# Keeping the per-batch residual and normalised tiles in rotating SBUF buffers instead of spilling them to a DRAM scratch

A Trainium2 kernel in raw Bass, reviewed for correctness before it was run.

## The reference

~~~python
import numpy as np
import jax
import jax.numpy as jnp
def _softmax(x, axis=-1):
    return jax.nn.softmax(x, axis=axis)
def _gelu(x):
    return jax.nn.gelu(x, approximate=True)
def _silu(x):
    return jax.nn.silu(x)
def _sigmoid(x):
    return jax.nn.sigmoid(x)
def _layernorm(x, axis=-1, eps=1e-05):
    m = jnp.mean(x, axis=axis, keepdims=True)
    v = jnp.var(x, axis=axis, keepdims=True)
    return (x - m) / jnp.sqrt(v + eps)
def _scatter_add(tgt, idx, src, axis=0):
    return tgt.at[idx].add(src)
def _segment_sum(src, seg, n):
    return jax.ops.segment_sum(src, seg, n)
kernel_name = 'mk_flamingo_gated_d1_seqx_r4_fad4f6'
def setup_inputs(seed: int=0):
    np.random.seed(seed)
    _w = jnp.asarray
    def _rec_inputs():
        import jax
        import jax.numpy as jnp
        _rk = jax.random.key(seed)
        x = -0.0002928 + 1 * jax.random.normal(jax.random.fold_in(_rk, 1), (8, 512, 256), jnp.float32)
        _lenS = 512 - jax.random.randint(jax.random.fold_in(_rk, 7), (8,), 0, max(1, 512 // 4) + 1, jnp.int32)
        _lenS2 = 512 - jax.random.randint(jax.random.fold_in(_rk, 8), (8,), 0, max(1, 512 // 4) + 1, jnp.int32)
        _ctx_1024P = jax.random.normal(jax.random.fold_in(_rk, 11), (8, 16, 256), jnp.float32)
        _ctx_1024c = jax.random.dirichlet(jax.random.fold_in(_rk, 511), 0.3 * jnp.ones((16,), jnp.float32), (8, 512))
        _ctx_1024t = jnp.einsum('bsk,bkd->bsd', _ctx_1024c, _ctx_1024P)
        _ctx_1024t = _ctx_1024t * jax.lax.rsqrt(jnp.mean(jnp.square(_ctx_1024t)) + 1e-12) * 0.953939
        ctx_1024 = -1.39393e-06 + 0.999914 * (_ctx_1024t + 0.3 * jax.random.normal(jax.random.fold_in(_rk, 611), (8, 512, 256), jnp.float32))
        _g = jax.random.normal(jax.random.fold_in(_rk, 9001), (2, 1), jnp.float32)
        _g = jnp.sign(_g) * jnp.maximum(jnp.abs(_g), 1.0) + (_g == 0) * 1.0
        g_xattn = _g[0]
        g_ffn = _g[1]
        return (x, ctx_1024, g_xattn, g_ffn)
    x, ctx_1024, g_xattn, g_ffn = _rec_inputs()
    def _L0_xattn_setup():
        import jax, jax.numpy as jnp
        import numpy as np
        NUM_HEADS = 16
        key = jax.random.key(seed)
        kq, kk, kv = jax.random.split(key, 3)
        B, S, DIM = (2, 512, 256)
        q = jax.random.normal(kq, (B, S, DIM), dtype=jnp.float32)
        k = jax.random.normal(kk, (B, S, DIM), dtype=jnp.float32)
        v = jax.random.normal(kv, (B, S, DIM), dtype=jnp.float32)
        return {'q': q, 'k': k, 'v': v}
    _L0_xattn_all = _L0_xattn_setup()
    _L0_xattn_in = {k: v for k, v in _L0_xattn_all.items() if k in ()}
    del _L0_xattn_all
    def _L0_ffn_setup():
        import jax, jax.numpy as jnp
        import numpy as np
        EMBED = 256
        HEADS = 16
        HEAD_DIM = EMBED // HEADS
        NUM_EXPERTS = 8
        TOP_K = 2
        HIDDEN = (int(2 * (4 * EMBED) / 3) + 63) // 64 * 64
        SEQ = 512
        BATCH = 2
        ROPE_BASE = 10000.0
        EPS = 1e-06
        def _rope_tables(seq_len, dim):
            inv_freq = 1.0 / ROPE_BASE ** (np.arange(0, dim, 2, dtype=np.float32) / dim)
            t = np.arange(seq_len, dtype=np.float32)
            freqs = np.einsum('i,j->ij', t, inv_freq)
            emb = np.concatenate([freqs, freqs], axis=-1)
            return (jnp.asarray(np.cos(emb)), jnp.asarray(np.sin(emb)))
        def _rotate_half(x):
            x1, x2 = jnp.split(x, 2, axis=-1)
            return jnp.concatenate([-x2, x1], axis=-1)
        def _rmsnorm(x, w):
            return x * jax.lax.rsqrt(jnp.mean(x * x, axis=-1, keepdims=True) + EPS) * w
        def _attention(x, wq, wk, wv, wo):
            B, S, _ = x.shape
            q = (x @ wq).reshape(B, S, HEADS, HEAD_DIM).transpose(0, 2, 1, 3)
            k = (x @ wk).reshape(B, S, HEADS, HEAD_DIM).transpose(0, 2, 1, 3)
            v = (x @ wv).reshape(B, S, HEADS, HEAD_DIM).transpose(0, 2, 1, 3)
            cos, sin = _rope_tables(S, HEAD_DIM)
            cos = cos[None, None]
            sin = sin[None, None]
            q = q * cos + _rotate_half(q) * sin
            k = k * cos + _rotate_half(k) * sin
            scale = HEAD_DIM ** (-0.5)
            scores = jnp.einsum('bhqd,bhkd->bhqk', q, k) * scale
            causal = jnp.triu(jnp.ones((S, S), bool), k=1)
            scores = jnp.where(causal, -jnp.inf, scores)
            attn = jax.nn.softmax(scores, axis=-1)
            out = jnp.einsum('bhqk,bhkd->bhqd', attn, v)
            out = out.transpose(0, 2, 1, 3).reshape(B, S, EMBED)
            return out @ wo
        def _moe(x, w_router, wg, wu, wd):
            B, S, E = x.shape
            xf = x.reshape(-1, E)
            logits = xf @ w_router
            probs = jax.nn.softmax(logits, axis=-1)
            topw, topi = jax.lax.top_k(probs, TOP_K)
            topw = topw / jnp.sum(topw, axis=-1, keepdims=True)
            combine = jnp.sum(jax.nn.one_hot(topi, NUM_EXPERTS, dtype=xf.dtype) * topw[..., None], axis=1)
            g = jax.nn.silu(jnp.einsum('td,xdh->txh', xf, wg))
            u = jnp.einsum('td,xdh->txh', xf, wu)
            eo = jnp.einsum('txh,xhd->txd', g * u, wd)
            out = jnp.einsum('txd,tx->td', eo, combine)
            return out.reshape(B, S, E)
        key = jax.random.key(seed)
        ks = jax.random.split(key, 12)
        s = 0.02
        return {'x': jax.random.normal(ks[0], (BATCH, SEQ, EMBED), jnp.float32), 'wq': jax.random.normal(ks[1], (EMBED, EMBED), jnp.float32) * s, 'wk': jax.random.normal(ks[2], (EMBED, EMBED), jnp.float32) * s, 'wv': jax.random.normal(ks[3], (EMBED, EMBED), jnp.float32) * s, 'wo': jax.random.normal(ks[4], (EMBED, EMBED), jnp.float32) * s, 'w_router': jax.random.normal(ks[5], (EMBED, NUM_EXPERTS), jnp.float32) * s, 'wg': jax.random.normal(ks[6], (NUM_EXPERTS, EMBED, HIDDEN), jnp.float32) * s, 'wu': jax.random.normal(ks[7], (NUM_EXPERTS, EMBED, HIDDEN), jnp.float32) * s, 'wd': jax.random.normal(ks[8], (NUM_EXPERTS, HIDDEN, EMBED), jnp.float32) * s, 'g1': jnp.ones((EMBED,), jnp.float32), 'g2': jnp.ones((EMBED,), jnp.float32)}
    _L0_ffn_all = _L0_ffn_setup()
    _L0_ffn_in = {k: v for k, v in _L0_ffn_all.items() if k in ('wq', 'wk', 'wv', 'wo', 'w_router', 'wg', 'wu', 'wd', 'g1', 'g2')}
    del _L0_ffn_all
    return {'x': x, 'ctx_1024': ctx_1024, 'g_xattn': g_xattn, 'g_ffn': g_ffn, 'L0_ffn_wq': _L0_ffn_in['wq'], 'L0_ffn_wk': _L0_ffn_in['wk'], 'L0_ffn_wv': _L0_ffn_in['wv'], 'L0_ffn_wo': _L0_ffn_in['wo'], 'L0_ffn_w_router': _L0_ffn_in['w_router'], 'L0_ffn_wg': _L0_ffn_in['wg'], 'L0_ffn_wu': _L0_ffn_in['wu'], 'L0_ffn_wd': _L0_ffn_in['wd'], 'L0_ffn_g1': _L0_ffn_in['g1'], 'L0_ffn_g2': _L0_ffn_in['g2']}
def reference(x, ctx_1024, g_xattn, g_ffn, L0_ffn_wq, L0_ffn_wk, L0_ffn_wv, L0_ffn_wo, L0_ffn_w_router, L0_ffn_wg, L0_ffn_wu, L0_ffn_wd, L0_ffn_g1, L0_ffn_g2):
    import jax
    import jax.numpy as jnp
    def _L0_xattn_ref(q, k, v):
        import jax, jax.numpy as jnp
        import numpy as np
        NUM_HEADS = 16
        B, S, dim = q.shape
        H = NUM_HEADS
        D = dim // H
        scale = D ** (-0.5)
        qh = q.reshape(B, S, H, D) * scale
        kh = k.reshape(B, S, H, D)
        vh = v.reshape(B, S, H, D)
        scores = jnp.einsum('bqhd,bkhd->bhqk', qh, kh)
        weights = jax.nn.softmax(scores, axis=-1)
        out = jnp.einsum('bhqk,bkhd->bqhd', weights, vh)
        return out.reshape(B, S, dim)
    def _L0_ffn_ref(x, wq, wk, wv, wo, w_router, wg, wu, wd, g1, g2):
        import jax, jax.numpy as jnp
        import numpy as np
        EMBED = 256
        HEADS = 16
        HEAD_DIM = EMBED // HEADS
        NUM_EXPERTS = 8
        TOP_K = 2
        HIDDEN = (int(2 * (4 * EMBED) / 3) + 63) // 64 * 64
        SEQ = 512
        BATCH = 2
        ROPE_BASE = 10000.0
        EPS = 1e-06
        def _rope_tables(seq_len, dim):
            inv_freq = 1.0 / ROPE_BASE ** (np.arange(0, dim, 2, dtype=np.float32) / dim)
            t = np.arange(seq_len, dtype=np.float32)
            freqs = np.einsum('i,j->ij', t, inv_freq)
            emb = np.concatenate([freqs, freqs], axis=-1)
            return (jnp.asarray(np.cos(emb)), jnp.asarray(np.sin(emb)))
        def _rotate_half(x):
            x1, x2 = jnp.split(x, 2, axis=-1)
            return jnp.concatenate([-x2, x1], axis=-1)
        def _rmsnorm(x, w):
            return x * jax.lax.rsqrt(jnp.mean(x * x, axis=-1, keepdims=True) + EPS) * w
        def _attention(x, wq, wk, wv, wo):
            B, S, _ = x.shape
            q = (x @ wq).reshape(B, S, HEADS, HEAD_DIM).transpose(0, 2, 1, 3)
            k = (x @ wk).reshape(B, S, HEADS, HEAD_DIM).transpose(0, 2, 1, 3)
            v = (x @ wv).reshape(B, S, HEADS, HEAD_DIM).transpose(0, 2, 1, 3)
            cos, sin = _rope_tables(S, HEAD_DIM)
            cos = cos[None, None]
            sin = sin[None, None]
            q = q * cos + _rotate_half(q) * sin
            k = k * cos + _rotate_half(k) * sin
            scale = HEAD_DIM ** (-0.5)
            scores = jnp.einsum('bhqd,bhkd->bhqk', q, k) * scale
            causal = jnp.triu(jnp.ones((S, S), bool), k=1)
            scores = jnp.where(causal, -jnp.inf, scores)
            attn = jax.nn.softmax(scores, axis=-1)
            out = jnp.einsum('bhqk,bhkd->bhqd', attn, v)
            out = out.transpose(0, 2, 1, 3).reshape(B, S, EMBED)
            return out @ wo
        def _moe(x, w_router, wg, wu, wd):
            B, S, E = x.shape
            xf = x.reshape(-1, E)
            logits = xf @ w_router
            probs = jax.nn.softmax(logits, axis=-1)
            topw, topi = jax.lax.top_k(probs, TOP_K)
            topw = topw / jnp.sum(topw, axis=-1, keepdims=True)
            combine = jnp.sum(jax.nn.one_hot(topi, NUM_EXPERTS, dtype=xf.dtype) * topw[..., None], axis=1)
            g = jax.nn.silu(jnp.einsum('td,xdh->txh', xf, wg))
            u = jnp.einsum('td,xdh->txh', xf, wu)
            eo = jnp.einsum('txh,xhd->txd', g * u, wd)
            out = jnp.einsum('txd,tx->td', eo, combine)
            return out.reshape(B, S, E)
        h = x + _attention(_rmsnorm(x, g1), wq, wk, wv, wo)
        y = h + _moe(_rmsnorm(h, g2), w_router, wg, wu, wd)
        return y
    x = x + jnp.tanh(g_xattn[0]) * _L0_xattn_ref(_layernorm(x, axis=-1), ctx_1024, ctx_1024)
    x = x + jnp.tanh(g_ffn[0]) * _L0_ffn_ref(_layernorm(x, axis=-1), L0_ffn_wq, L0_ffn_wk, L0_ffn_wv, L0_ffn_wo, L0_ffn_w_router, L0_ffn_wg, L0_ffn_wu, L0_ffn_wd, L0_ffn_g1, L0_ffn_g2)
    return x
_drawn_inputs = setup_inputs
def setup_inputs(seed=0):
    import zlib
    import numpy as np
    out = dict(_drawn_inputs(seed))
    spreads = {'L0_ffn_g1': (1.0, 0.6), 'L0_ffn_g2': (1.0, 0.2)}
    factors = {'L0_ffn_wq': 8.0, 'L0_ffn_wk': 8.0}
    for name, (base, spread) in spreads.items():
        noise = np.random.default_rng([zlib.crc32(name.encode()), seed]).standard_normal(out[name].shape)
        drawn = base * np.exp(spread * noise) if base else spread * noise
        out[name] = jnp.asarray(drawn.astype(out[name].dtype))
    for name, factor in factors.items():
        out[name] = (out[name] * factor).astype(out[name].dtype)
    return out
~~~

## The kernel before

This version passed the check below.

Parts that the change does not touch are left out, as marked.

~~~python
from contextlib import ExitStack
import numpy as np
import concourse.bass as bass
from concourse import mybir
ALU = mybir.AluOpType
ACT = mybir.ActivationFunctionType
AX = mybir.AxisListType
F32, BF16, F32R = mybir.dt.float32, mybir.dt.bfloat16, mybir.dt.float32r
I32, U32 = mybir.dt.int32, mybir.dt.uint32
P = 128
B, S, D = 8, 512, 256
H, DH = 16, 16
E, F = 8, 704
QT = S // P
DC = D // P
HG = 4
MAX_RING = 3
G = H // HG
KROWS = 6 * DH
STACK_LOADS = 6
NEGROWS = 3
DX = D + 2
T = B * S
NT = T // P
CAP = T + P
TILES = 2 * T // P + E - 1
SPARE = TILES - 2 * T // P
ROWS = E * CAP + SPARE * P
FH = F // 2
FC = (F + P - 1) // P
FP = FC * P
TAIL = F - (FC - 1) * P
OWNERS = 4
WG, WD = DC * F, FC * D
WALL = 2 * WG + WD
SCALE = float(DH) ** -0.5
MASKED = -3.0e38
LAST = B - 1
VALUES_AT = 1
# ... lines 40 to 74 left out
PIECES_AT = ((0,), (1,), (2,), (3,), (4,), (5,), (6, 7), ())
# ... lines 76 to 80 left out
AUX_USES = (("hn1", "own", DC), ("q", "own", DC), ("k", "own", DC), ("v", "own", DC), ("att", "past", DC), ("wo", "past", DC),
# ... lines 82 to 92 left out
AUX_TURN = aux_turns()
# ... lines 94 to 105 left out
def host_constants():
# ... lines 107 to 119 left out
    rope = np.stack([np.tile(np.cos(emb).T, (P // DH, 1)), np.tile((np.sin(emb) * sign).T, (P // DH, 1))], 1)
# ... lines 121 to 125 left out
def table_constants():
    return np.repeat(np.arange(TILES, dtype=np.float32), E)[None]
def flamingo_block(nc, x, ctx, g_xattn, g_ffn, wq, wk, wv, wo, w_router, wg, wu, wd, g1, g2, out):
    squares, rope, small = host_constants()
    c_squares = nc.inline_tensor(squares, "c_squares").ap()
    c_rope = nc.inline_tensor(rope, "c_rope").ap()
    c_small = nc.inline_tensor(small, "c_small").ap()
    c_table = nc.inline_tensor(table_constants(), "c_table").ap()
    pieces = [(w_, c * P, 1, n * WG + c * F, F) for n, w_ in enumerate((wg, wu)) for c in range(DC)]
    pieces += [(wd, k * P, 2, 2 * WG + k * D, 2 * D) for k in (0, 2)] + [(wd, k * P, 1, 2 * WG + k * D, D) for k in (4, 5)]
    def scratch(name, shape, dt=F32):
        return nc.dram_tensor(name, shape, dt, kind="Internal").ap()
    parts_d = {(a, o): scratch(f"parts_{a}_{o}", (B, 3, DH, H, S), BF16) for a in ("cross", "own") for o in "qk"}
    kept_d = scratch("kept", (B, 2, P, QT, D))
    rows_in = scratch("rows_in", (ROWS, DX))
    w_split = scratch("w_split", (E, P, 2, WALL))
    x_d = x.rearrange("b (t p) d -> b p t d", p=P)
    ctx_d = ctx.rearrange("b (t p) d -> b p t d", p=P)
    out_d = out.rearrange("b (t p) d -> b p t d", p=P)
    out_rows = out.rearrange("b s d -> (b s) d")
    outer = ExitStack()
    with outer:
        def sb(name, shape, dt=F32, stack=None):
            return (stack or outer).enter_context(nc.sbuf_tensor(name, list(shape), dt))
        def sem(name, stack=None):
            return (stack or outer).enter_context(nc.semaphore(name))
# ... lines 152 to 163 left out
        with ExitStack() as st:
# ... lines 165 to 169 left out
            rope_sb = s1("rope_sb", 2, S)
            w_sb = {n: s1("sb_" + n, DC, D) for n in ("wq", "wk", "wv", "wo")}
            wr_sb = s1("wr_sb", DC, E)
            gates_in = sb("gates_in", (1, 2), F32, st)
            half = s1("half", 2 * QT)
            q_stack = [s1(f"q_stack{g}", HG, S, dt=BF16) for g in range(G)]
            k_stack = [s1(f"k_stack{g}", HG, S, dt=BF16) for g in range(G)]
            probs = s1("probs", 2, HG, S)
            v_of = {"cross": s1("v_cross", QT, H, 32), "own": s1("v_own", QT, H, 32)}
            x_in, ctx_in = s1("x_in", QT, D), s1("ctx_in", QT, D)
            xq = s1("xq", QT, D)
            x1, xn, hn1 = s1("x1", QT, D), s1("xn", QT, D), s1("hn1", QT, D)
            att = {"cross": s1("att_cross", QT, D), "own": s1("att_own", QT, D)}
            hn1_t, flat_q, flat_k = s1("hn1_t", DC, S), s1("flat_q", DC, S), s1("flat_k", DC, S)
            turned, with_cos = s1("turned", DC, S), s1("with_cos", DC, S)
            rest = s1("rest", DC, S)
            parts = {"q": s1("parts_q", 3, DC, S, dt=BF16), "k": s1("parts_k", 3, DC, S, dt=BF16)}
            out_t = s1("out_t", S)
            own_t = s1("own_t", DC, S)
            kept = s1("kept_sb", 2, QT, D)
            h, hn2, base = s1("h", QT, D), s1("hn2", QT, DX), s1("base_sb", QT, D)
            hn2_t = own_t
            w_in, w_parts = s1("w_in", F), s1("w_parts", 2, F, dt=F32R)
            neg = s1("neg", 2, HG, QT)
            neg_rest = s1("neg_rest", 2, HG * QT)
            neg_parts = s1("neg_parts", 2, NEGROWS, HG * QT, dt=BF16)
            neg_rows = sb("neg_rows", (NEGROWS * HG * QT, P), BF16, st)
            recip = s1("recip", HG * QT)
            st_x, mv_x = s1("st_x", QT, 6), s1("mv_x", QT, 2)
            st_1, mv_1 = s1("st_1", QT, 6), s1("mv_1", QT, 2)
            r_x, r_1, r_h = s1("r_x", QT), s1("r_1", 2 * QT), s1("r_h", QT)
            tmp_r, less_mean = s1("tmp_r", QT), s1("less_mean", 2, QT)
            sq, ss = s1("sq", D), s1("ss", QT)
# ... lines 203 to 210 left out
            def bank(name, dt=F32, n=512):
                return st.enter_context(nc.psum_tensor(name, [P, n], dt))
            max_ps = [bank(f"max_ps{n}") for n in range(MAX_RING)]
            key_ps = [bank("key_ps0"), bank("key_ps1")]
            pv_ps, turn_ps = bank("pv_ps"), bank("turn_ps")
            aux = bank("aux")
            turn_b = turn_ps[:, :].bitcast(BF16)
            names = """ld_const ld_w ready_c ready_b ready_v gate_mm gate_act
                max_mm max_red neg_split neg_tr neg_ev neg_dma
                key_mm exp_done pv_mm out_ev post_tr post_norm post_rc
                x_ld ctx_ld xa_ld kept_ld kept_st base_st x_stat x_rstd x_norm v_cross aux_full aux_free
                x1_stat x1_rstd x1_norm dve pool xn_done
                rope_q rope_k rope_used x_parts c_parts oq_parts ok_parts x_st c_st oq_st ok_st
                h_sq h_rstd h_norm h_base gap_r gap_exp hot_r
                rank_r route scat w_in_ld w_part_st tab_ld pad_at pad""".split()
            m = {n: sem("s_" + n, st) for n in names}
            s_stack = [sem(f"s_stack{g}", st) for g in range(G)]
            class Chain:
                def __init__(self, eng, s):
                    self.eng, self.s, self.n = eng, s, 0
                def link(self, ins):
                    ins.then_inc(self.s, 1)
                    self.n += 1
                    self.eng.wait_ge(self.s, self.n)
            def aux_full(eng, name, b, c):
                eng.wait_ge(m["aux_full"], AUX_TURN[name, b, c] + 1)
            def aux_free(eng, name, b, c):
                if b >= 0:
                    eng.wait_ge(m["aux_free"], AUX_TURN[name, b, c] + 1)
            def aux_turn(eng, name, b, c):
                if AUX_TURN[name, b, c]:
                    eng.wait_ge(m["aux_free"], AUX_TURN[name, b, c])
            block = st.enter_context(nc.Block())
            @block.sync
            def _(sp):
                sp.dma_start(x_in[:, :, :], x_d[0]).then_inc(m["x_ld"], 16)
                sp.dma_start(ctx_in[:, :, :], ctx_d[0]).then_inc(m["ctx_ld"], 16)
                sp.dma_start(squares_sb[:, :, :], c_squares).then_inc(m["ld_const"], 16)
                sp.dma_start(ident[:, :], c_squares[:, 0, :]).then_inc(m["ld_const"], 16)
# ... lines 250 to 255 left out
                def load_x(step):
                    if step.ahead is None:
                        return
                    b = step.ahead
                    step.wait(sp, m["x_norm"], b)
                    sp.dma_start(x_in[:, :, :], x_d[b]).then_inc(m["x_ld"], 16)
                    if b:
                        aux_full(sp, "c", b - 1, DC - 1)
                    step.wait(sp, m["v_cross"], b)
                    sp.dma_start(ctx_in[:, :, :], ctx_d[b]).then_inc(m["ctx_ld"], 16)
                def load_stack(step, which, b, u, g):
                    step.wait(sp, m["key_mm"], (u - 1) * (16 * G) + (16 * g + 16))
# ... lines 268 to 281 left out
                    step.wait(sp, m[ready], b + 1)
                    for part in range(3):
                        for c in range(DC):
                            dst = parts_d[kind, o][b][part, :, c * 8:(c + 1) * 8, :]
                            sp.dma_start(dst.rearrange("d h t -> h d t"), parts[o][:, part, c, :]).then_inc(m[done], 16)
                def body(step):
                    cross, own, past, ahead = step.cross, step.own, step.past, step.ahead
                    if cross is not None:
                        load_stack(step, "cross", cross, step.u_cross, 1)
                    if own is not None:
                        step.wait(sp, m["xn_done"], own + 1)
                        sp.dma_start(kept_d[own, 0], x1[:, :, :]).then_inc(m["kept_st"], 16)
                        sp.dma_start(kept_d[own, 1], xn[:, :, :]).then_inc(m["kept_st"], 16)
                    load_x(step)
                    if cross is not None:
                        load_stack(step, "cross", cross, step.u_cross, 2)
                    if past is not None:
                        step.wait(sp, m["kept_st"], (past + 1) * 32)
                        step.wait(sp, m["h_base"], past)
                        for n in range(2):
                            sp.dma_start(kept[:, n, :, :], kept_d[past, n]).then_inc(m["kept_ld"], 16)
                    if cross is not None:
                        load_stack(step, "cross", cross, step.u_cross, 3)
                        step.wait(sp, m["kept_st"], cross * 32)
                        step.wait(sp, m["xn_done"], cross)
                        sp.dma_start(x1[:, :, :], x_d[cross]).then_inc(m["xa_ld"], 16)
                    if own is not None:
                        store_parts(step, "own", "q", own, "oq_parts", "oq_st")
                        store_parts(step, "own", "k", own, "ok_parts", "ok_st")
                        for g in range(G):
                            load_stack(step, "own", own, step.u_own, g)
                    if ahead is not None:
                        store_parts(step, "cross", "q", ahead, "x_parts", "x_st")
                        store_parts(step, "cross", "k", ahead, "c_parts", "c_st")
                        u_next = 0 if step.i == -2 else step.u_own + 1
                        load_stack(step, "cross", ahead, u_next, 0)
                    if past is not None:
                        step.wait(sp, m["h_base"], past + 1)
                        sp.dma_start(out_d[past], base[:, :, :]).then_inc(m["base_st"], 16)
                for name, w in (("wq", wq), ("wk", wk), ("wv", wv), ("wo", wo)):
                    sp.dma_start(w_sb[name][:, :, :], w.rearrange("(c p) n -> p c n", p=P)).then_inc(m["ld_w"], 16)
# ... lines 323 to 326 left out
                def sp_body(step):
                    if step.i == -2:
                        store_parts(step, "cross", "q", 0, "x_parts", "x_st")
                        store_parts(step, "cross", "k", 0, "c_parts", "c_st")
                        load_stack(step, "cross", 0, 0, 0)
                    else:
                        body(step)
                run_steps(sp, sp_body)
                sp.wait_ge(m["x1_norm"], B)
                sp.wait_ge(m["kept_st"], 32 * B)
                sp.dma_start(xn[0:1, :, :].rearrange("p t d -> p (t d)")[:, 0:TILES * E], c_table).then_inc(m["tab_ld"], 16)
                sp.wait_ge(m["pad_at"], 1)
                for e in range(E):
                    at = sp.value_load(pad_i[0:1, e:e + 1], min_val=0, max_val=ROWS - P)
                    sp.dma_start(rows_in[bass.ds(at, P), :], padding[:, :]).then_inc(m["pad"], 16)
                sp.wait_ge(m["pad"], 16 * E)
                sp.wait_ge(m["base_st"], 16 * B)
                sp.wait_ge(m["kept_st"], 32 * B)
                sp.wait_ge(m["ld_w"], 16 * (5 + SPARE))
            @block.tensor
            def _(pe):
                mm = nc.tensor.matmul
                tr = nc.tensor.transpose
                pe.wait_ge(m["ready_c"], 1)
                pe.wait_ge(m["ld_const"], 16 * 8)
                mm(aux[:, 0:2], squares_sb[0:1, 4, :], gates_in[0:1, 0:2], start=True, stop=True).then_inc(m["gate_mm"], 1)
                pe.wait_ge(m["gate_act"], 1)
# ... lines 354 to 386 left out
                def value_unit(step, unit, kt, hd):
# ... lines 388 to 391 left out
                    if kt == 0 and hd == 0:
                        step.wait(pe, m["out_ev"], n)
                        if g == 0:
                            if own:
                                aux_free(pe, "v", b, DC - 1)
                            else:
                                step.wait(pe, m["v_cross"], b + 1)
                    q0 = kt * P if own else 0
                    mm(pv_ps[32 * hd:32 * hd + 32, q0:S], v_of["own" if own else "cross"][:, kt, g * HG + hd, :],
# ... lines 401 to 423 left out
                def turn(name, b, c, src):
                    aux_turn(pe, name, b, c)
                    for t in range(QT):
                        r = tr(aux[:, t * P:(t + 1) * P], src[:, t, c * P:(c + 1) * P], ident[:, :])
                    r.then_inc(m["aux_full"], 1)
                def project(name, b, o, c, w, src):
                    if c == 0:
                        aux_turn(pe, name, b, o)
                    r = mm(aux[:, :], w[:, c, o * P:(o + 1) * P], src[:, c, :], start=(c == 0), stop=(c == DC - 1))
                    if c == DC - 1:
                        r.then_inc(m["aux_full"], 1)
                def project_rows(name, b, t, src, w):
                    if t % 2 == 0:
# ... lines 437 to 440 left out
                    if t % 2:
                        r.then_inc(m["aux_full"], 1)
                def extra(step, s, kt, hd):
                    own, past, ahead = step.own, step.past, step.ahead
# ... lines 445 to 473 left out
                    if ahead is not None:
                        for c, at in enumerate((72, 76)):
                            if u == at:
                                step.wait(pe, m["x_norm"], ahead + 1)
                                turn("x", ahead, c, xq)
                        for c, at in enumerate((80, 84)):
                            if u == at:
                                step.wait(pe, m["ctx_ld"], (ahead + 1) * 16)
                                turn("c", ahead, c, ctx_in)
                    if past is not None:
# ... lines 484 to 487 left out
                        if u == 99:
                            aux_free(pe, "hn2", past, DC - 1)
                            for t in range(QT):
                                for c in range(DC):
                                    r = mm(aux[:, t * E:(t + 1) * E], hn2_t[:, c, t * P:(t + 1) * P], wr_sb[:, c, :],
                                           start=(c == 0), stop=(c == DC - 1))
                            r.then_inc(m["aux_full"], 1)
                        if u == 108:
                            step.wait(pe, m["hot_r"], past + 1)
                            aux_turn(pe, "rank", past, 0)
                            for t in range(QT + 1):
                                for s_ in range(min(t + 1, QT)):
                                    r = mm(aux[:, t * E:(t + 1) * E], before_b if s_ == t else ones_b, hot_b[:, s_, :],
                                           start=(s_ == 0), stop=(s_ == min(t, QT - 1)))
                            r.then_inc(m["aux_full"], 1)
                def body(step):
                    body_start(step)
# ... lines 505 to 525 left out
            def _(act):
# ... lines 527 to 529 left out
                def exp_unit(step, unit, kt, hd):
# ... lines 531 to 536 left out
                    act.activation(probs[:, kt % 2, hd, q0:S], key_ps[j % 2][:, q0:S], ACT.Exp).then_inc(m["exp_done"], 1)
                def evacuate(name, b, c, dst, scale=1.0):
                    aux_full(act, name, b, c)
                    plain = isinstance(scale, float)
                    act.activation(dst[:, c, :], aux[:, :], ACT.Copy if plain else ACT.Identity, scale=scale if plain else scale[:, c:c + 1])\
                        .then_inc(m["aux_free"], 1)
                def extra(step, s, kt, hd):
                    own, past, ahead = step.own, step.past, step.ahead
                    u = 16 * s + HG * kt + hd
                    if own is not None:
                        if u < 2:
                            if u == 0:
                                step.wait(act, m["xn_done"], own + 1)
                                if own:
                                    aux_full(act, "hn1", own - 1, DC - 1)
                            for t in (2 * u, 2 * u + 1):
                                r = act.activation(hn1[:, t, :], xn[:, t, :], ACT.Identity, scale=r_1[:, QT + t:QT + t + 1])
                            if u == 1:
                                r.then_inc(m["x1_norm"], 1)
                        for c, at in enumerate((6, 10)):
                            if u == at:
                                if own:
                                    aux_full(act, "v", own - 1, DC - 1)
                                evacuate("hn1", own, c, hn1_t, g1_sb)
                        for c, at in enumerate((14, 18)):
                            if u == at:
# ... lines 563 to 568 left out
                        for c, at in enumerate((35, 40)):
                            if u == at:
# ... lines 571 to 573 left out
                                act.activation(v_of["own"][:, 2 * c:2 * c + 2, :, 0:DH],
                                               aux[:, :].rearrange("p (t h d) -> p t h d", t=2, d=DH), ACT.Copy).then_inc(m["aux_free"], 1)
                    if past is not None:
                        for c, at in enumerate((52, 56)):
# ... lines 578 to 639 left out
            def _(dve):
# ... lines 641 to 683 left out
                def extra(step, s, kt, hd):
# ... lines 685 to 708 left out
                    if ahead is not None:
                        if at[:2] == (3, 2):
                            if hd == 0:
                                step.wait(dve, m["x_ld"], (ahead + 1) * 16)
                                step.wait(dve, m["x_norm"], ahead)
                            r = v.bn_stats(st_x[:, hd, :], x_in[:, hd, :])
                            if hd == QT - 1:
                                chain.link(r)
                        if at == (3, 3, 0):
                            for t in range(QT):
                                r = v.bn_aggr(mv_x[:, t, :], st_x[:, t, :])
                            r.then_inc(m["x_stat"], 1)
                    if past is not None:
                        for c, where_ in enumerate(((3, 3, 0), (4, 0, 0))):
                            if at == where_:
                                if c == 0:
                                    step.wait(dve, m["kept_ld"], (past + 1) * 32)
                                    step.wait(dve, m["h_norm"], past)
                                    step.wait(dve, m["h_sq"], past * QT)
                                    step.wait(dve, m["h_base"], past)
                                aux_full(dve, "wo", past, c)
                                v.tensor_tensor(h[:, 2 * c:2 * c + 2, :], kept[:, 1, 2 * c:2 * c + 2, :],
                                                aux[:, :].rearrange("p (t d) -> p t d", t=2), ALU.add).then_inc(m["aux_free"], 1)
                    if at == (6, 1, 2) and past is not None:
                        aux_full(dve, "lg", past, 0)
                        v.tensor_copy(lg[:, :, :], aux[:, 0:QT * E].rearrange("p (t e) -> p t e", e=E)).then_inc(m["aux_free"], 1)
                        aux_free(dve, "lg", past, 0)
                        for t in range(QT):
                            r = v.max(top[:, t, :], lg[:, t, :])
                        chain.link(r)
                        step.wait(dve, m["gap_exp"], past)
# ... lines 740 to 754 left out
                    if at == (6, 3, 2) and past is not None:
# ... lines 756 to 760 left out
                        chain.link(v.tensor_tensor(where[:, :, :], ranks, so_far, ALU.add))
                        v.tensor_tensor(count[:, :], aux[:, QT * E:(QT + 1) * E], count[:, :], ALU.add).then_inc(m["aux_free"], 1)
                        aux_free(dve, "rank", past, 0)
                        v.tensor_tensor(where[:, :, :], where[:, :, :], regions, ALU.add).then_inc(m["rank_r"], 1)
# ... lines 765 to 778 left out
                        chain.link(v.tensor_scalar(weight[:, :, :].rearrange("p a b -> p (a b)"),
                                                   mix[:, :, :].rearrange("p a b -> p (a b)"), gate[:, 1:2], None, ALU.mult))
                        v.tensor_scalar(token[:, :], token[:, :], float(S), None, ALU.add).then_inc(m["route"], 1)
                    if cross is not None:
                        for c, where_ in enumerate(((7, 0, 0), (7, 0, 2))):
                            if at == where_:
                                if c == 0:
                                    step.wait(dve, m["xa_ld"], (cross + 1) * 16)
                                    step.wait(dve, m["post_norm"], step.u_cross * G + 4)
                                    step.wait(dve, m["kept_st"], cross * 32)
                                two = slice(2 * c, 2 * c + 2)
                                chain.link(v.scalar_tensor_tensor(out=x1[:, two, :], in0=att["cross"][:, two, :], scalar=gate[:, 0:1],
                                                                  in1=x1[:, two, :], op0=ALU.mult, op1=ALU.add))
                        for c, where_ in enumerate(((7, 0, 1), (7, 0, 3))):
                            if at == where_:
                                for t in (2 * c, 2 * c + 1):
                                    r = v.bn_stats(st_1[:, t, :], x1[:, t, :])
                                chain.link(r)
                        if at == (7, 1, 0):
                            step.wait(dve, m["x1_rstd"], cross)
                            for t in range(QT):
                                r = v.bn_aggr(mv_1[:, t, :], st_1[:, t, :])
                            r.then_inc(m["x1_stat"], 1)
                def table(v, chain):
                    link = chain.link
                    dve.wait_ge(m["rope_used"], 2 * B)
                    line = lambda buf, c, n, dt=F32: buf[0:1, c, 0:n] if dt == F32 else buf[0:1, c, 0:n].bitcast(dt)
                    by_expert = lambda a: a.rearrange("p (t e) -> p t e", e=E)
                    end_f, full_f, cum, ones_e = (line(turned, 0, (n + 1) * E)[:, n * E:] for n in range(4))
                    skip, full_i = line(turned, 0, 5 * E)[:, 4 * E:], line(turned, 0, 6 * E)[:, 5 * E:].bitcast(I32)
                    rest_of_line = turned[0:1, 1, :]
                    expert_f, row_f, start_f, float_f = (rest_of_line[:, n * TILES:(n + 1) * TILES] for n in range(4))
                    int_a, int_b = (rest_of_line[:, n * TILES:(n + 1) * TILES].bitcast(I32) for n in (4, 5))
                    tile_no = by_expert(xn[0:1, :, :].rearrange("p t d -> p (t d)")[:, 0:TILES * E])
                    passed = by_expert(with_cos[0:1, :, :].rearrange("p c t -> p (c t)")[:, 0:TILES * E])
                    among = by_expert(xq[0:1, :, :].rearrange("p t d -> p (t d)")[:, 0:TILES * E])
                    link(v.tensor_tensor(end_f, count[0:1, :], region_e[0:1, :], ALU.add))
                    v.tensor_copy(pad_i[:, :], end_f).then_inc(m["pad_at"], 1)
                    link(v.tensor_scalar(full_i, count[0:1, :], float(P - 1), None, ALU.add))
                    link(v.tensor_scalar(full_i, full_i, P.bit_length() - 1, None, ALU.logical_shift_right))
                    link(v.tensor_copy(full_f, full_i))
                    link(v.memset(ones_e, 1.0))
                    link(v.tensor_tensor_scan(cum, ones_e, full_f, 0.0, ALU.mult, ALU.add))
                    dve.wait_ge(m["tab_ld"], 16)
                    wide = lambda a: a.rearrange("p (t e) -> p t e", t=1).broadcast_to([1, TILES, E])
                    link(v.tensor_tensor(passed, wide(cum), tile_no, ALU.is_le))
                    link(v.tensor_reduce(expert_f, passed, op=ALU.add, axis=AX.X))
# ... lines 826 to 856 left out
            def _(pool):
# ... lines 858 to 884 left out
                def split_piece(step, k):
# ... lines 886 to 894 left out
                    g_.dma_start(w_split[e][:, :, at:at + width], w_parts[:, :, 0:width].bitcast(F32)).then_inc(m["w_part_st"], 16)
                def rsqrt(step, dst, src, scale, eps):
                    chain.link(g_.tensor_scalar(tmp_r[:, :].rearrange("p (a b) -> p a b", b=1), src, scale, eps, ALU.mult, ALU.add))
                    return g_.tensor_tensor(dst, tmp_r[:, :], half[:, 0:QT], ALU.pow)
                def less(k, mv):
                    chain.link(g_.tensor_scalar(less_mean[:, k, :].rearrange("p (a b) -> p a b", b=1), mv[:, :, 0:1], -1.0, 0.0, ALU.mult, ALU.add))
                def normalise(k, dst, src, rstd, done):
                    for t in range(QT):
                        r = g_.tensor_scalar(dst[:, t, :], src[:, t, :], less_mean[:, k, t:t + 1], rstd[:, t:t + 1], ALU.add, ALU.mult)
# ... lines 904 to 914 left out
                def extra(step, s):
# ... lines 916 to 926 left out
                    if s == 3 and ahead is not None:
                        step.wait(pool, m["x_stat"], ahead + 1)
                        step.wait(pool, m["x_norm"], ahead)
                        less(0, mv_x)
                        rsqrt(step, r_x[:, :], mv_x[:, :, 1:2], 1.0, 1e-5).then_inc(m["x_rstd"], 1)
                        step.wait(pool, m["x_rstd"], ahead + 1)
                        if ahead:
                            aux_full(pool, "x", ahead - 1, DC - 1)
                        normalise(0, xq, x_in, r_x, "x_norm")
                    if s == 4 and past is not None:
                        step.wait(pool, m["h_sq"], (past + 1) * QT)
                        step.wait(pool, m["h_norm"], past)
                        rsqrt(step, r_h[:, :], ss[:, :].rearrange("p (a b) -> p a b", b=1), 1.0 / D, 1e-6).then_inc(m["h_rstd"], 1)
                    if s == 6 and past is not None:
                        step.wait(pool, m["base_st"], past * 16)
                        aux_free(pool, "wo", past, DC - 1)
                        step.wait(pool, m["kept_ld"], (past + 1) * 32)
                        chain.link(g_.tensor_scalar(base[:, :, :], h[:, :, :], gate[:, 1:2], 0.0, ALU.mult, ALU.add))
                        g_.tensor_tensor(base[:, :, :], base[:, :, :], kept[:, 0, :, :], ALU.add).then_inc(m["h_base"], 1)
                    if s in (4, 5) and ahead is not None and not (s == 4 and splits_on_dve(step)):
                        o = "qk"[s - 4]
                        src, name, done = ((flat_q, "x", "x_parts"), (flat_k, "c", "c_parts"))[s - 4]
                        aux_free(pool, name, ahead, DC - 1)
                        if own is not None:
                            sent = ("oq_st" if s == 4 else "ok_st", (own + 1) * 96)
                        else:
                            sent = ("x_st" if s == 4 else "c_st", ahead * 96)
                        split(step, src, parts[o], done, ahead + 1, sent)
                    if s == 6 and ahead is not None:
                        if cross is not None:
                            step.wait(pool, m["pv_mm"], (step.u_cross + 1) * (G * 16))
                        step.wait(pool, m["ctx_ld"], (ahead + 1) * 16)
                        g_.tensor_scalar(v_of["cross"][:, :, :, 0:DH].rearrange("p t h d -> p (t h) d"),
                                         ctx_in[:, :, :].rearrange("p t (h d) -> p (t h) d", d=DH), 1.0, 0.0, ALU.mult, ALU.add)\
                            .then_inc(m["v_cross"], 1)
                    if s == 7 and cross is not None:
                        step.wait(pool, m["x1_stat"], cross + 1)
                        step.wait(pool, m["x1_norm"], cross)
                        less(1, mv_1)
                        chain.link(rsqrt(step, r_1[:, 0:QT], mv_1[:, :, 1:2], 1.0, 1e-5))
                        var = mv_1[:, :, 1:2].rearrange("p a b -> p (a b)")
                        chain.link(g_.tensor_tensor(tmp_r[:, :], var, r_1[:, 0:QT], ALU.mult))
                        chain.link(g_.tensor_tensor(tmp_r[:, :], tmp_r[:, :], r_1[:, 0:QT], ALU.mult))
                        rsqrt(step, r_1[:, QT:2 * QT], tmp_r[:, :].rearrange("p (a b) -> p a b", b=1), 1.0, 1e-6).then_inc(m["x1_rstd"], 1)
                        step.wait(pool, m["x1_rstd"], cross + 1)
                        normalise(1, xn, x1, r_1, "xn_done")
                def scatter(b, k):
                    pool.wait_ge(m["route"], b + 1)
                    pool.wait_ge(m["h_norm"], b + 1)
                    if b or k:
                        pool.wait_ge(m["scat"], b * (2 * QT * 16) + k * (QT * 16))
                    chain.link(g_.tensor_copy(hn2[:, :, D + 1:DX], weight[:, k, :].rearrange("p (t e) -> p t e", e=1)))
                    for t in range(QT):
                        g_.indirect_dma_start(
                            out=rows_in, out_offset=bass.IndirectOffsetOnAxis(ap=pos_i[:, k * QT + t:k * QT + t + 1], axis=0),
# ... lines 982 to 1007 left out
        with ExitStack() as st:
# ... lines 1009 to 1019 left out
            def bank(name):
                return st.enter_context(nc.psum_tensor(name, [P, 512], F32))
# ... lines 1022 to 1028 left out
            W_LOADS = 3 * 16
# ... lines 1030 to 1052 left out
            def _(pool):
# ... lines 1054 to 1081 left out
                for n in range(2):
                    pool.wait_ge(far_st[n], stored(TILES - 1 if TILES % 2 != n else TILES - 2))
            @block.vector
            def _(dve):
                v = nc.vector
                def owner(j):
                    wait(dve, x_ld[j % 2], landed(j))
                    if j >= OWNERS:
                        dve.wait_ge(far_st[j % 2], stored(j - OWNERS))
# ... lines 1091 to 1127 left out
            def _(act):
                def load(j):
                    at = act.value_load(row_i[0:1, j:j + 1], min_val=0, max_val=ROWS - P)
                    act.dma_start(rows_sb[j % 2][:, :], rows_in[bass.ds(at, P), :]).then_inc(x_ld[j % 2], 16)
                def rows(j):
                    act.wait_ge(m["x_tr"], j + 1)
                    wait(act, m["up_mm"], j * 2)
                    for c in range(DC):
                        act.activation(rows_t[:, 0, c, :], rows_ps[:, c * P:(c + 1) * P], ACT.Identity, scale=g2_sb[:, c:c + 1]).then_inc(m["x_ev"], 1)
                load(0)
                load(1)
# ... lines 1139 to 1157 left out
            def _(pe):
# ... lines 1159 to 1161 left out
                def turn_rows(j):
                    wait(pe, m["x_ev"], j * DC)
                    wait(pe, m["x_lo"], j * DC)
                    pe.wait_ge(x_ld[j % 2], landed(j))
                    for c in range(DC):
                        r = tr(rows_ps[:, c * P:(c + 1) * P], rows_sb[j % 2][:, c * P:(c + 1) * P], ident[:, :])
                    r.then_inc(m["x_tr"], 1)
                PASSES = ((0, 0), (0, 1), (1, 0))
# ... lines 1170 to 1215 left out
_INS = ["x", "ctx_1024", "g_xattn", "g_ffn", "L0_ffn_wq", "L0_ffn_wk", "L0_ffn_wv", "L0_ffn_wo", "L0_ffn_w_router",
        "L0_ffn_wg", "L0_ffn_wu", "L0_ffn_wd", "L0_ffn_g1", "L0_ffn_g2"]
def kernel(**inputs):
# ... lines 1219 to 1222 left out
    for name in _INS:
        a = np.ascontiguousarray(inputs[name])
        arrays[f"in_{name}"] = a
        args.append(nc.dram_tensor(f"in_{name}", a.shape, mybir.dt.from_np(a.dtype), kind="ExternalInput").ap())
    out = nc.dram_tensor("out_0", (B, S, D), F32, kind="ExternalOutput").ap()
# ... lines 1228 to 1231 left out
~~~

## The change

The attention phase used to store `x1` and `xn` of each batch in the DRAM scratch `kept_d` and load them back into `kept` one step later. The new version holds them on chip: three `x1_of` buffers cover the batches in `cross`, `own` and `past`, and two `xn_of` buffers cover the shorter life of `xn`. The store and load DMAs and the semaphores `kept_st` and `kept_ld` go away. Reuse of a buffer is now guarded by `h_base` for `x1_of` and by the `aux` turn of "wo" for `xn_of`.

~~~diff
--- before.py
+++ after.py
@@ -135,9 +135,8 @@
     pieces += [(wd, k * P, 2, 2 * WG + k * D, 2 * D) for k in (0, 2)] + [(wd, k * P, 1, 2 * WG + k * D, D) for k in (4, 5)]
     def scratch(name, shape, dt=F32):
         return nc.dram_tensor(name, shape, dt, kind="Internal").ap()
     parts_d = {(a, o): scratch(f"parts_{a}_{o}", (B, 3, DH, H, S), BF16) for a in ("cross", "own") for o in "qk"}
-    kept_d = scratch("kept", (B, 2, P, QT, D))
     rows_in = scratch("rows_in", (ROWS, DX))
     w_split = scratch("w_split", (E, P, 2, WALL))
     x_d = x.rearrange("b (t p) d -> b p t d", p=P)
     ctx_d = ctx.rearrange("b (t p) d -> b p t d", p=P)
@@ -177,17 +176,18 @@
             probs = s1("probs", 2, HG, S)
             v_of = {"cross": s1("v_cross", QT, H, 32), "own": s1("v_own", QT, H, 32)}
             x_in, ctx_in = s1("x_in", QT, D), s1("ctx_in", QT, D)
             xq = s1("xq", QT, D)
-            x1, xn, hn1 = s1("x1", QT, D), s1("xn", QT, D), s1("hn1", QT, D)
+            x1_of = [s1(f"x1_{n}", QT, D) for n in range(3)]
+            xn_of = [s1(f"xn_{n}", QT, D) for n in range(2)]
+            hn1 = s1("hn1", QT, D)
             att = {"cross": s1("att_cross", QT, D), "own": s1("att_own", QT, D)}
             hn1_t, flat_q, flat_k = s1("hn1_t", DC, S), s1("flat_q", DC, S), s1("flat_k", DC, S)
             turned, with_cos = s1("turned", DC, S), s1("with_cos", DC, S)
             rest = s1("rest", DC, S)
             parts = {"q": s1("parts_q", 3, DC, S, dt=BF16), "k": s1("parts_k", 3, DC, S, dt=BF16)}
             out_t = s1("out_t", S)
             own_t = s1("own_t", DC, S)
-            kept = s1("kept_sb", 2, QT, D)
             h, hn2, base = s1("h", QT, D), s1("hn2", QT, DX), s1("base_sb", QT, D)
             hn2_t = own_t
             w_in, w_parts = s1("w_in", F), s1("w_parts", 2, F, dt=F32R)
             neg = s1("neg", 2, HG, QT)
@@ -217,9 +217,9 @@
             turn_b = turn_ps[:, :].bitcast(BF16)
             names = """ld_const ld_w ready_c ready_b ready_v gate_mm gate_act
                 max_mm max_red neg_split neg_tr neg_ev neg_dma
                 key_mm exp_done pv_mm out_ev post_tr post_norm post_rc
-                x_ld ctx_ld xa_ld kept_ld kept_st base_st x_stat x_rstd x_norm v_cross aux_full aux_free
+                x_ld ctx_ld xa_ld base_st x_stat x_rstd x_norm v_cross aux_full aux_free
                 x1_stat x1_rstd x1_norm dve pool xn_done
                 rope_q rope_k rope_used x_parts c_parts oq_parts ok_parts x_st c_st oq_st ok_st
                 h_sq h_rstd h_norm h_base gap_r gap_exp hot_r
                 rank_r route scat w_in_ld w_part_st tab_ld pad_at pad""".split()
@@ -287,25 +287,15 @@
                 def body(step):
                     cross, own, past, ahead = step.cross, step.own, step.past, step.ahead
                     if cross is not None:
                         load_stack(step, "cross", cross, step.u_cross, 1)
-                    if own is not None:
-                        step.wait(sp, m["xn_done"], own + 1)
-                        sp.dma_start(kept_d[own, 0], x1[:, :, :]).then_inc(m["kept_st"], 16)
-                        sp.dma_start(kept_d[own, 1], xn[:, :, :]).then_inc(m["kept_st"], 16)
                     load_x(step)
                     if cross is not None:
                         load_stack(step, "cross", cross, step.u_cross, 2)
-                    if past is not None:
-                        step.wait(sp, m["kept_st"], (past + 1) * 32)
-                        step.wait(sp, m["h_base"], past)
-                        for n in range(2):
-                            sp.dma_start(kept[:, n, :, :], kept_d[past, n]).then_inc(m["kept_ld"], 16)
                     if cross is not None:
                         load_stack(step, "cross", cross, step.u_cross, 3)
-                        step.wait(sp, m["kept_st"], cross * 32)
-                        step.wait(sp, m["xn_done"], cross)
-                        sp.dma_start(x1[:, :, :], x_d[cross]).then_inc(m["xa_ld"], 16)
+                        step.wait(sp, m["h_base"], cross - 2)
+                        sp.dma_start(x1_of[cross % 3][:, :, :], x_d[cross]).then_inc(m["xa_ld"], 16)
                     if own is not None:
                         store_parts(step, "own", "q", own, "oq_parts", "oq_st")
                         store_parts(step, "own", "k", own, "ok_parts", "ok_st")
                         for g in range(G):
@@ -332,17 +322,16 @@
                     else:
                         body(step)
                 run_steps(sp, sp_body)
                 sp.wait_ge(m["x1_norm"], B)
-                sp.wait_ge(m["kept_st"], 32 * B)
-                sp.dma_start(xn[0:1, :, :].rearrange("p t d -> p (t d)")[:, 0:TILES * E], c_table).then_inc(m["tab_ld"], 16)
+                sp.wait_ge(m["aux_free"], AUX_TURN["wo", LAST, DC - 1] + 1)
+                sp.dma_start(xn_of[0][0:1, :, :].rearrange("p t d -> p (t d)")[:, 0:TILES * E], c_table).then_inc(m["tab_ld"], 16)
                 sp.wait_ge(m["pad_at"], 1)
                 for e in range(E):
                     at = sp.value_load(pad_i[0:1, e:e + 1], min_val=0, max_val=ROWS - P)
                     sp.dma_start(rows_in[bass.ds(at, P), :], padding[:, :]).then_inc(m["pad"], 16)
                 sp.wait_ge(m["pad"], 16 * E)
                 sp.wait_ge(m["base_st"], 16 * B)
-                sp.wait_ge(m["kept_st"], 32 * B)
                 sp.wait_ge(m["ld_w"], 16 * (5 + SPARE))
             @block.tensor
             def _(pe):
                 mm = nc.tensor.matmul
@@ -549,9 +538,9 @@
                                 step.wait(act, m["xn_done"], own + 1)
                                 if own:
                                     aux_full(act, "hn1", own - 1, DC - 1)
                             for t in (2 * u, 2 * u + 1):
-                                r = act.activation(hn1[:, t, :], xn[:, t, :], ACT.Identity, scale=r_1[:, QT + t:QT + t + 1])
+                                r = act.activation(hn1[:, t, :], xn_of[own % 2][:, t, :], ACT.Identity, scale=r_1[:, QT + t:QT + t + 1])
                             if u == 1:
                                 r.then_inc(m["x1_norm"], 1)
                         for c, at in enumerate((6, 10)):
                             if u == at:
@@ -721,14 +710,13 @@
                     if past is not None:
                         for c, where_ in enumerate(((3, 3, 0), (4, 0, 0))):
                             if at == where_:
                                 if c == 0:
-                                    step.wait(dve, m["kept_ld"], (past + 1) * 32)
                                     step.wait(dve, m["h_norm"], past)
                                     step.wait(dve, m["h_sq"], past * QT)
                                     step.wait(dve, m["h_base"], past)
                                 aux_full(dve, "wo", past, c)
-                                v.tensor_tensor(h[:, 2 * c:2 * c + 2, :], kept[:, 1, 2 * c:2 * c + 2, :],
+                                v.tensor_tensor(h[:, 2 * c:2 * c + 2, :], xn_of[past % 2][:, 2 * c:2 * c + 2, :],
                                                 aux[:, :].rearrange("p (t d) -> p t d", t=2), ALU.add).then_inc(m["aux_free"], 1)
                     if at == (6, 1, 2) and past is not None:
                         aux_full(dve, "lg", past, 0)
                         v.tensor_copy(lg[:, :, :], aux[:, 0:QT * E].rearrange("p (t e) -> p t e", e=E)).then_inc(m["aux_free"], 1)
@@ -784,16 +772,15 @@
                             if at == where_:
                                 if c == 0:
                                     step.wait(dve, m["xa_ld"], (cross + 1) * 16)
                                     step.wait(dve, m["post_norm"], step.u_cross * G + 4)
-                                    step.wait(dve, m["kept_st"], cross * 32)
-                                two = slice(2 * c, 2 * c + 2)
+                                two, x1 = slice(2 * c, 2 * c + 2), x1_of[cross % 3]
                                 chain.link(v.scalar_tensor_tensor(out=x1[:, two, :], in0=att["cross"][:, two, :], scalar=gate[:, 0:1],
                                                                   in1=x1[:, two, :], op0=ALU.mult, op1=ALU.add))
                         for c, where_ in enumerate(((7, 0, 1), (7, 0, 3))):
                             if at == where_:
                                 for t in (2 * c, 2 * c + 1):
-                                    r = v.bn_stats(st_1[:, t, :], x1[:, t, :])
+                                    r = v.bn_stats(st_1[:, t, :], x1_of[cross % 3][:, t, :])
                                 chain.link(r)
                         if at == (7, 1, 0):
                             step.wait(dve, m["x1_rstd"], cross)
                             for t in range(QT):
@@ -808,9 +795,9 @@
                     skip, full_i = line(turned, 0, 5 * E)[:, 4 * E:], line(turned, 0, 6 * E)[:, 5 * E:].bitcast(I32)
                     rest_of_line = turned[0:1, 1, :]
                     expert_f, row_f, start_f, float_f = (rest_of_line[:, n * TILES:(n + 1) * TILES] for n in range(4))
                     int_a, int_b = (rest_of_line[:, n * TILES:(n + 1) * TILES].bitcast(I32) for n in (4, 5))
-                    tile_no = by_expert(xn[0:1, :, :].rearrange("p t d -> p (t d)")[:, 0:TILES * E])
+                    tile_no = by_expert(xn_of[0][0:1, :, :].rearrange("p t d -> p (t d)")[:, 0:TILES * E])
                     passed = by_expert(with_cos[0:1, :, :].rearrange("p c t -> p (c t)")[:, 0:TILES * E])
                     among = by_expert(xq[0:1, :, :].rearrange("p t d -> p (t d)")[:, 0:TILES * E])
                     link(v.tensor_tensor(end_f, count[0:1, :], region_e[0:1, :], ALU.add))
                     v.tensor_copy(pad_i[:, :], end_f).then_inc(m["pad_at"], 1)
@@ -939,11 +926,10 @@
                         rsqrt(step, r_h[:, :], ss[:, :].rearrange("p (a b) -> p a b", b=1), 1.0 / D, 1e-6).then_inc(m["h_rstd"], 1)
                     if s == 6 and past is not None:
                         step.wait(pool, m["base_st"], past * 16)
                         aux_free(pool, "wo", past, DC - 1)
-                        step.wait(pool, m["kept_ld"], (past + 1) * 32)
                         chain.link(g_.tensor_scalar(base[:, :, :], h[:, :, :], gate[:, 1:2], 0.0, ALU.mult, ALU.add))
-                        g_.tensor_tensor(base[:, :, :], base[:, :, :], kept[:, 0, :, :], ALU.add).then_inc(m["h_base"], 1)
+                        g_.tensor_tensor(base[:, :, :], base[:, :, :], x1_of[past % 3][:, :, :], ALU.add).then_inc(m["h_base"], 1)
                     if s in (4, 5) and ahead is not None and not (s == 4 and splits_on_dve(step)):
                         o = "qk"[s - 4]
                         src, name, done = ((flat_q, "x", "x_parts"), (flat_k, "c", "c_parts"))[s - 4]
                         aux_free(pool, name, ahead, DC - 1)
@@ -968,9 +954,10 @@
                         chain.link(g_.tensor_tensor(tmp_r[:, :], var, r_1[:, 0:QT], ALU.mult))
                         chain.link(g_.tensor_tensor(tmp_r[:, :], tmp_r[:, :], r_1[:, 0:QT], ALU.mult))
                         rsqrt(step, r_1[:, QT:2 * QT], tmp_r[:, :].rearrange("p (a b) -> p a b", b=1), 1.0, 1e-6).then_inc(m["x1_rstd"], 1)
                         step.wait(pool, m["x1_rstd"], cross + 1)
-                        normalise(1, xn, x1, r_1, "xn_done")
+                        aux_free(pool, "wo", cross - 2, DC - 1)
+                        normalise(1, xn_of[cross % 2], x1_of[cross % 3], r_1, "xn_done")
                 def scatter(b, k):
                     pool.wait_ge(m["route"], b + 1)
                     pool.wait_ge(m["h_norm"], b + 1)
                     if b or k:
~~~

## The check

The check is the build for the chip, then a run in the instruction-level simulator with its race detector on. The run must end, and the outputs must be finite and agree with the reference within bounds. The ways it can end:

A. it passes
B. a data race: two accesses to the same memory (SBUF, PSUM or DRAM) that nothing orders, a PSUM bank conflict among them
C. a semaphore race: a wait that different increments can meet, or an increment or clear that is not ordered with a wait and can change what the wait sees
D. deadlock or hang: instructions wait on each other for ever, whether the build finds the cycle, the simulator stops, or the run times out
E. NaN or inf turns up in an output or on the way
F. wrong values: finite, but they differ from the reference by more than the check allows
G. a read of memory that was never written or still holds another tile's data, or an access out of bounds
H. the build refuses the kernel: no space, an operand or instruction that the hardware rules do not allow, or a check of the builder such as low-precision accumulation
I. the chip stops the program with an error

## The review, before the run

The visible code implies that step i has `cross` = i+1, `own` = i, `past` = i-1 and `ahead` = i+2, for i from -2. Some bodies are left out, so a few orderings are inferred.

**x1_of data.** In step i the live batches are i-1, i and i+1, which take three distinct slots. The DMA for `cross` overwrites batch cross-3, whose last reader is Pool's `base += x1_of[past%3]`. That instruction raises `h_base` to cross-2, which is exactly the new SP wait. For cross = 3 the wait is 1, met by batch 0's base in step 1. Values of zero or below are already passed to `step.wait`: `load_stack` with u=0, g=0 gives -48. Pool's read follows DVE's write through `x1_stat`. Safe.

**xn_of data.** Pool writes batch b in slot s=7 of step b-1, over batch b-2.
- ACT's read of b-2 is covered by `x1_norm >= cross`.
- DVE's read for `h` is covered by `aux_free(pool, "wo", cross - 2, DC - 1)`, and `b >= 0` guards the first two batches.
- DVE's read without `kept_ld` is ordered transitively: `xn_done`, ACT's hn1, the PE projections, then `aux_full` for "wo".

Safe.

**Table reuse of xn_of[0].** It needs 71*8 = 568 floats of 1024. SP waits for `x1_norm` B and for the last "wo" to be freed, which covers batch 6's reads of slot 0. Safe.

**Space.** Five 4 KiB tiles replace four, so 4 KiB more per partition. The visible tiles come to roughly 183 KiB. The Trainium skill's SBUF page gives about 208 KiB usable, so it should fit.

**Deadlock.** SP already waits for the same `h_base` value at the end of the previous step, and Pool already waits for the same "wo" turn at s=6. No new cycle.

**Numerics.** Operands and formulas are unchanged.

**xa_ld, the least trusted place.** All x1 loads share this one semaphore, and DVE waits `(cross + 1) * 16` at (7,0,0). Before the change, SP waited `xn_done >= cross` before each load. That proved DVE had passed its wait for the earlier load. The `xn_done` wait at the top of `own` did the same. Both are gone, and `h_base >= cross - 2` says nothing about the previous load.

For cross >= 2 there is probably an indirect order. For cross >= 2 the `load_stack` for g=3 waits for the last `key_mm` of the previous step's own unit. PE should reach that only after `max_red` results that DVE issues behind (7,0,0).

For cross = 1 that path is missing, because step -1 has no own unit:
- Load 0 is issued in step -1, and DVE waits `xa_ld >= 16` in slot 7 of that step.
- In step 0, `load_stack` with u=1 and g=1, 2, 3 needs `key_mm` of 32, 48 and 64. Unit 0 alone supplies these, by slot 5 of step -1.
- `load_x` needs `x_norm >= 2`, `aux_full` of ("c",1,1) from PE slot 5, and `v_cross >= 2` from Pool slot 6. None of these follows DVE's slot 7.
- The new wait is `h_base >= -1`, which is no wait.

SP may therefore issue load 1 while nothing proves that load 0 landed or that DVE passed its wait. Both loads add 16 to `xa_ld`, so the wait for 16 can be met by load 1 or by a mix. The destinations are separate slots, so the tripled buffer does not help the semaphore. The Trainium skill's DMA page warns of this: two DMAs in flight on one semaphore can satisfy a wait meant for the first, and a shared issuing queue does not give completion order. The visible `x_ld`, `ctx_ld` and `base_st` loads and stores are each issued only after the earlier wait was consumed; `xa_ld` no longer is.

The remaining doubt is whether the detector treats two SP loads as ordered. In real time load 0 is almost certainly done first, so values would come out right.

Chances: A 0.36, B 0.06, C 0.48, D 0.02, E 0.01, F 0.02, G 0.01, H 0.03, I 0.01.

Forecast: C.

## The result

The version failed with a semaphore race.

~~~text
SemaphoreRace: SP (I-170) increments semaphore 122:s_xa_ld from 16 to 32 and is not ordered after DVE (I-14317)'s wait for it >= 16, which can be met by SP (I-120) (incremented it to 16) and also by this update: on hardware the wait may pass after either.
~~~

## The repair

A later version passed the same check. Against the failing version:

~~~diff
--- before.py
+++ after.py
@@ -288,18 +288,19 @@
                     cross, own, past, ahead = step.cross, step.own, step.past, step.ahead
                     if cross is not None:
                         load_stack(step, "cross", cross, step.u_cross, 1)
                     load_x(step)
                     if cross is not None:
                         load_stack(step, "cross", cross, step.u_cross, 2)
                     if cross is not None:
                         load_stack(step, "cross", cross, step.u_cross, 3)
                         step.wait(sp, m["h_base"], cross - 2)
+                        step.wait(sp, m["x1_stat"], cross)
                         sp.dma_start(x1_of[cross % 3][:, :, :], x_d[cross]).then_inc(m["xa_ld"], 16)
                     if own is not None:
                         store_parts(step, "own", "q", own, "oq_parts", "oq_st")
                         store_parts(step, "own", "k", own, "ok_parts", "ok_st")
                         for g in range(G):
                             load_stack(step, "own", own, step.u_own, g)
                     if ahead is not None:
                         store_parts(step, "cross", "q", ahead, "x_parts", "x_st")
                         store_parts(step, "cross", "k", ahead, "c_parts", "c_st")
~~~

## Why

**The fault.** Every load of `x1` raises one semaphore: `sp.dma_start(x1_of[cross % 3][:, :, :], x_d[cross]).then_inc(m["xa_ld"], 16)`. DVE waits for it with `step.wait(dve, m["xa_ld"], (cross + 1) * 16)` at (7, 0, 0). A rising count says which load has landed when load n+1 is issued after DVE has passed its wait for load n; with no order of load n+1 after that wait or after load n's completion it does not.

Counting one load of 16 per `cross`, the message reads as follows. The update from 0 to 16 is the load for `cross` = 0. The update from 16 to 32 is the load for `cross` = 1. The DVE wait for >= 16 is the one for `cross` = 0. The checker finds nothing that puts the second update after that wait, so either load's increments could help to meet it.

**What used to order them.** The old version had `step.wait(sp, m["xn_done"], cross)` directly before the load. For `cross` = 1 that required `xn_done` >= 1. Pool raises `xn_done` after waiting for `x1_stat`, and DVE raises `x1_stat` at (7, 1, 0), after its `xa_ld` wait in program order. So the chain from DVE's wait to the next load was closed. The `own + 1` wait before the stores to `kept_d` closed it as well. The change removed both: the stores to `kept_d` were gone and `x1` had become three buffers.

**What replaced them.** `step.wait(sp, m["h_base"], cross - 2)` guards reuse of the slot. For `cross` = 1 the value is -1, which holds nothing back. Three slots keep the two loads apart in memory, but both still count in `xa_ld`.

**The repair.** One line is added: `step.wait(sp, m["x1_stat"], cross)`. DVE raises `x1_stat` once per batch, on the last `bn_aggr`, after the `xa_ld` wait of the same batch. For `cross` = 1 the line requires one increment, which exists only after DVE has passed its wait for 16. At that time only the first load has been issued, so only it can have met the wait. The same holds on each later trip. This is a real ordering, not a silencing of the check. It should not close a cycle: the awaited `x1_stat` belongs to the previous batch, which the previous step handles, and the later version did pass.

**What has nothing to do with it.** The race does not involve the rotation of `xn_of`, the `aux_free(pool, "wo", cross - 2, DC - 1)` guard, the table reuse of `xn_of[0]` or the removal of `kept` and `kept_d` as storage. The repair leaves them all as they were, and that version passed. The `h_base` wait stays because it answers a different question, namely whether the old contents of the slot have been read.

**Not settled.** The message reports one pair, at 16 and 32. It does not show whether later trips were also unordered or were covered indirectly by the `key_mm` waits of the `own` unit in `load_stack`. The line `xn_done` >= `cross` restored before the load should serve as well, by the chain above (not run). A separate semaphore per `x1_of` slot, with the slot-reuse wait kept, is another possible form (not run).

## On a chip

The hazard exists on a chip: the Trainium skill's DMA page says that two DMAs in flight on one semaphore can let a wait pass before the first has fully landed, and DVE would then read stale or unwritten parts of `x1`. By the code, the two loads are separated by many other waits, such as `load_x` needing later `x_norm` and `v_cross` counts, so the first load would very probably have landed and wrong data would be rare; no chip run is shown.

## The review in hindsight

The review named the fault, the semaphore, the trip and the letter. The deciding step was to ask what each removed wait had proved besides its stated purpose: "That proved DVE had passed its wait for the earlier load." It then put the first trips into the new guard and found "`h_base >= -1`, which is no wait", and it went through the `load_stack` and `load_x` waits to see whether any followed DVE's slot 7.

One flaw is real but small. The review held back on "whether the detector treats two SP loads as ordered". The message turns on whether the second increment is ordered after DVE's wait, not on the order of the two issues. The review had already cited the skill page that a shared issuing queue gives no completion order, so for the chip this doubt was answered; no page says what the detector models, and 0.36 for a pass was on the high side. Its statement that trips from `cross` = 2 on are "probably" covered is neither confirmed nor refuted by the single report.

## What to carry to other kernels

When a spill or a store is removed, list every wait that goes with it and ask what else each one ordered, in particular whether it kept the producer of a counting semaphore behind the consumer's previous wait. More buffers separate the data, but not the counts: for loads that share one semaphore and are each waited for by their own count, check that each load is issued after the wait for the one before, or give each slot in flight its own semaphore and check that a slot's next load is issued after the last wait on it. Put the first trips' numbers into a new guard, since a value of zero or below holds nothing back.
